# Two graph neural network layers with edge attention and layer normalisation

A Trainium2 kernel in raw Bass, and a series of changes to it. Each change is traced through the code, then its result is given.

The kernel keeps every engine on its own instruction stream and orders them with named semaphores. Weight chunks stream through `W_raw`; the scalar engine makes the high part `W_hi`, the vector engine or GpSimd makes the remainder `W_lo`, and the tensor engine multiplies both into `G0` and `G1` in PSUM. Edges from index `E_ST` on are sorted into tiles of 128, their keys go through a DRAM scratch into `key_rows`, and loops of gather, reduce and scatter over `NT` tiles build their attention logits. Counters such as `act_step`, `dve_step` and `pe_step` stand for positions in the stage lists, so a wait on a stage is a wait on its index plus one. Softmax, update, normalisation and the second layer follow, in part in buffers allocated after `regions.close()`.

## The inputs

The reference program's inputs, by name, type and shape:

~~~text
x: float32 [256, 1024]
src: int32 [8192]
dst: int32 [8192]
L0_gnn_W_hh: float32 [2048, 1024]
L0_gnn_b_hh: float32 [1024]
L0_gnn_W_oo: float32 [2048, 1024]
L0_gnn_b_oo: float32 [1024]
L0_gnn_W_ho: float32 [2048, 1024]
L0_gnn_b_ho: float32 [1024]
L0_gnn_W_a: float32 [1024, 1]
L0_gnn_b_a: float32 [1]
L0_gnn_W_hn: float32 [2048, 1024]
L0_gnn_b_hn: float32 [1024]
L0_gnn_W_on: float32 [2048, 1024]
L0_gnn_b_on: float32 [1024]
L1_gnn_W: float32 [1024, 1024]
L1_gnn_a: float32 [1, 2048]
~~~

## The kernel

This version passes the check below. Parts that the changes do not touch are left out, as marked.

~~~python
from contextlib import ExitStack
import concourse.bass as bass
from concourse import mybir
P = 128
N = 256
D = 1024
E = 8192
NH = 64
E_HH, E_OO = 128, 640
E_ST = E_HH + E_OO
E_HO = E - E_ST
JH = E_HO // P
JS = JH // 2
JO = E_OO // P
Q = 64
NC = (N // Q) ** 2
U = 4
NT = -(-(JH + NC - 1) // U) * U
TURNS = NT // U
LAG = 6
KC = D // P
NS = 4
NB = 4
SLOPE, EPS_L1, EPS_LN = 0.1, 1e-5, 1e-5
BIG = 3.0e38
# ... lines 26 to 30 left out
ALU = mybir.AluOpType
ACT = mybir.ActivationFunctionType
AX = mybir.AxisListType.X
AXY = mybir.AxisListType.XY
def gnn_two_layers(nc, x, src, dst, W_hh, b_hh, W_oo, b_oo, W_ho, b_ho, W_a, b_a, W_hn, b_hn, W_on, b_on,
                   L1_W, L1_a, out):
    ctx = ExitStack()
    with ctx:
        def sb(name, shape, dt=F32, stack=ctx):
            return stack.enter_context(nc.sbuf_tensor(name, shape, dt))
        def sem(name):
            return ctx.enter_context(nc.semaphore(name))
        x_nat = sb("x_nat", [P, 2, D])
        xT_hi = sb("xT_hi", [P, KC, N], F32R)
        xT_lo = sb("xT_lo", [P, KC, N], F32R)
        W_raw = sb("W_raw", [P, NS, 2, D])
# ... lines 47 to 71 left out
        junk = sb("junk", [P, 2, D], BF16)
        small = sb("small", [P, 64])
        eps_ln = sb("eps_ln", [P, 1])
        warm = sb("warm", [P, 4])
        ba_bc = sb("ba_bc", [P, 1])
        S_log = sb("S_log", [P, 3, 2, N])
        S_cnt = sb("S_cnt", [P, 3, 2, N])
        regions = ExitStack()
# ... lines 80 to 115 left out
        sort.close()
        key_rows = sb("key_rows", [P, 2, NT * P], U8, regions)
        x_both = sb("x_both", [P, KC, 2, 2, Q], F32R, regions)
        top_static = sb("top_static", [P, 2, N], F32, regions)
        regions.close()
        last = ExitStack()
        PT = sb("PT", [P, 2, N], F32, last)
# ... lines 123 to 127 left out
        h1 = sb("h1", [P, 2, D], F32, last)
        y1 = sb("y1", [P, 2, D], F32, last)
        y2 = sb("y2", [P, 2, D], F32, last)
        last.close()
        soft = junk[:, 0, :].bitcast(F32)
        key_dram = nc.dram_tensor("key_rows_scratch", [2, NT, P], U8, kind="Internal").ap()
        ps = ctx.enter_context(nc.psum_tensor("ps", [P, 4096], F32))
        G0, G1 = ps[:, 0:2048], ps[:, 2048:4096]
        def flat(T, a=0, b=KC):
            return T[:, a:b, :].rearrange("p c n -> p (c n)")
        def bank(b):
            return ps[:, b * 512:(b + 1) * 512]
        x_in = sem("x_in")
        edges_in = sem("edges_in")
        hh_rows_in = sem("hh_rows_in")
        st_rows_in = sem("st_rows_in")
        consts_in = sem("consts_in")
        biases_in = sem("biases_in")
        w_in = [sem(f"w_in{i}") for i in range(NS)]
        hi_made = sem("hi_made")
        lo_made = sem("lo_made")
        lo_pool = sem("lo_pool")
        chunk_used = sem("chunk_used")
        pool_done = sem("pool_done")
        dve_done = sem("dve_done")
        setup_done = sem("setup_done")
        pe_step = sem("pe_step")
        act_step = sem("act_step")
        dve_step = sem("dve_step")
        placed = sem("placed")
        keys_out = sem("keys_out")
        keys_back = sem("keys_back")
        st_oh = sem("st_oh")
        st_made = sem("st_made")
        dist_made = sem("dist_made")
        oh_made = sem("oh_made")
        keys_staged = sem("keys_staged")
        gathered = sem("gathered")
        reduced = sem("reduced")
        ones_made = sem("ones_made")
        last_made = sem("last_made")
        sc_made = sem("sc_made")
        quarter_hi = sem("quarter_hi")
        scattered = sem("scattered")
        both_made = sem("both_made")
        out_in = sem("out_in")
        stream = [("hh", W_hh, k) for k in range(0, 2 * KC, 2)]
        stream += [("oo", W_oo, k) for k in range(0, 2 * KC, 2)]
        stream += [("ho", W_ho, k) for k in range(0, 2 * KC, 2)]
        for k in range(0, 2 * KC, 2):
            stream += [("hn", W_hn, k), ("on", W_on, k)]
        stream += [("l1", L1_W, k) for k in range(0, KC, 2)]
        chunks = [(name, k + i) for name, _, k in stream for i in range(2)]
        turn = {key: n for n, key in enumerate(chunks)}
        END = {"hh": 16, "ooA": 24, "ooB": 32, "hoA": 40, "hoB": 48, "updx": 64, "upd": 80, "h1": 88}
        UX = END["hoB"] + 12
        def by_pool(n):
            return NB < n < END["hh"] and n % 3 == 2 or END["ooB"] + NB <= n < UX and n % 2 == 1                 or n >= UX and n % 4 == 3
        def lo_count(n, pool):
            return sum(by_pool(m) == pool for m in range(n + 1))
        PE_STAGES = ["xT", "ghT0", "ghT1", "totals", "perm0", "perm1", "keysT", "hoB_0", "PT", "zT0", "zT1", "q1", "x1T0", "x1T1", "h_0", "albc", "hp0", "hp1"]
        ACT_STAGES = ["xT", "ghT0", "ghT1", "ooA_hi", "ooB_hi0", "ooB_hi1", "soft", "zT0", "both0", "zT1", "both1", "q0_low", "q1_low",
                      "sd0", "x1_0", "sd1", "x1T0", "x1T1", "h1_0", "h1_1", "lrelu", "elu0", "elu1", "sd2", "out0",
                      "sd3"]
        DVE_STAGES = ["tot", "xT", "ghT0", "ghT1", "slots", "tiles0", "steer", "D_hh", "ooA_b", "ooA_lo", "ooB_lo", "key0",
# ... lines 193 to 195 left out
        def pe_at(s):
            return PE_STAGES.index(s) + 1
        def act_at(s):
            return ACT_STAGES.index(s) + 1
        def dve_at(s):
            return DVE_STAGES.index(s) + 1
        block = ctx.enter_context(nc.Block())
        @block.sync
        def _(sp):
            for k, v in enumerate((src, dst)):
                sp.dma_start(st_row[:, k, 0:E_HH], v[0:E_HH].partition_broadcast(P)).then_inc(hh_rows_in, 16)
            sp.dma_start(x_nat[:], x.rearrange("(h p) d -> p h d", p=P)).then_inc(x_in, 16)
            for n, (name, W, k) in enumerate(stream):
# ... lines 209 to 221 left out
        def _(pool):
            mine = [0]
            def link(ins):
                mine[0] += 1
                ins.then_inc(pool_done, 1)
                pool.wait_ge(pool_done, mine[0])
            ga = nc.gpsimd
            exact = dict(allow_small_or_imprecise_dtypes=True)
# ... lines 230 to 240 left out
            ga.memset(eps_ln[:], EPS_LN).then_inc(pool_done, 1)
            pool.wait_ge(pool_done, 11)
            mine[0] = 11
            link(ga.affine_select(out=ident[:], in_=ident[:], compare_op=ALU.not_equal, fill=1.0, base=0,
# ... lines 245 to 251 left out
            ga.nop().then_inc(setup_done, 1)
            pool.wait_ge(hh_rows_in, 32)
            for k in range(2):
                for h in range(2):
                    ga.tensor_scalar(st_ohT[:, k, h, :], st_row[:, k, 0:P], pcol[:, 1 + h:2 + h], None,
                                     ALU.is_equal).then_inc(st_oh, 1)
            def oo_onehots(t):
                if t >= 3:
                    pool.wait_ge(gathered, t - 2)
                for k in range(2):
                    edges_of = st_row[:, k, E_HH:E_ST].rearrange("p (m t) -> p t m", t=JO)[:, t - 1, :]
                    for h in range(2):
                        ga.tensor_scalar(st_ohTr[:, t % 2, k, h, :], edges_of, pcol[:, 1 + h:2 + h], None,
                                         ALU.is_equal).then_inc(st_oh, 1)
            def place(s):
                cols = slice(s * JS, (s + 1) * JS)
                if s == 0:
                    pool.wait_ge(dve_step, dve_at("slots"))
                    link(ga.tensor_tensor(pos_oh[:], slot_f[:, 1, cols].unsqueeze(2).broadcast_to([P, JS, P]),
                                          irow[:, 0:P].unsqueeze(1).broadcast_to([P, JS, P]), ALU.subtract))
                    link(ga.tensor_scalar(pos_oh[:], pos_oh[:], 0.0, None, ALU.is_equal))
                pool.wait_ge(dve_step, dve_at(f"tiles{s}"))
                for k in range(2):
                    ins = ga.tensor_tensor(tile_val[:, :, k, :], tile_oh[:],
                                           val[:, k, cols].unsqueeze(2).broadcast_to([P, JS, NT]), ALU.mult)
                    link(ins)
                ga.nop().then_inc(placed, 1)
            def lows(a, b):
                for n in range(a, b):
                    if by_pool(n):
                        pool.wait_ge(hi_made, n + 1)
                        ga.tensor_tensor(W_lo[:, n % NB, :], W_raw[:, n // 2 % NS, n % 2, :],
                                         W_hi[:, n % NB, :].bitcast(F32), ALU.subtract).then_inc(lo_pool, 1)
            pool.wait_ge(st_rows_in, 32)
            oo_onehots(1)
            oo_onehots(2)
            lows(0, END["hh"])
            place(0)
            oo_onehots(3)
# ... lines 291 to 293 left out
            def settle(n):
                ga.tensor_tensor(spare[0:1, n:n + 1], zero_b[0:1, 0:1], zero_b[0:1, 1:2], ALU.add)
            def ho_turn(i):
                first = isinstance(i, int)
                if not first:
                    pool.wait_ge(sc_made, 2 * U * i)
                pool.wait_ge(reduced, 1 + JO + U * (i + 1))
                if not first:
                    settle(0)
                ga.tensor_copy(keys_now[:], keys[:, 0:U, :] if first else keys[:, bass.ds(U * i, U), :])                   .then_inc(keys_staged, 1)
                pool.wait_ge(keys_staged, i + 1)
                for b in range(U):
                    if not first and b % 2 == 0:
                        pool.wait_ge(scattered, 1 + JO + U * (i - 1) + b + 2)
                        settle(1 + b)
                    ga.tensor_scalar(sc_r[:, b, 0, :], irow[:, 1:Q + 1], keys_now[:, b, 0:1],
                                     keys_now[:, b, 2:3], ALU.is_equal, ALU.mult).then_inc(sc_made, 1)
                    ga.tensor_scalar(sc_l[:, b, :], irow[:, 1:P + 1], keys_now[:, b, 1:2], None,
                                     ALU.is_equal).then_inc(sc_made, 1)
            lows(END["hh"], END["hoA"] + NB + 2)
            pool.wait_ge(dve_step, dve_at("key_u8"))
            pool.dma_start(key_dram.rearrange("k t m -> t k m"), key_u8[:]).then_inc(keys_out, 16)
            lows(END["hoA"] + NB + 2, END["hoA"] + NB + 4)
            pool.wait_ge(keys_out, 16)
            pool.dma_start(key_rows[:].rearrange("p k n -> p (k n)"),
                           key_dram.rearrange("k t m -> (k t m)").partition_broadcast(P)).then_inc(keys_back, 16)
            for q in range(2):
                for i, part in enumerate((xT_hi, xT_lo) if q == 0 else (xT_lo, xT_hi)):
                    ga.tensor_copy(x_both[:, :, q, i, :], part[:, :, q * Q:(q + 1) * Q]).then_inc(both_made, 1)
            lows(END["hoA"] + NB + 4, END["hoB"] + NB)
            ho_turn(0)
            with pool.Fori(1, TURNS - 1) as i:
                ho_turn(i)
            lows(END["hoB"] + NB, len(chunks))
        @block.scalar
        def _(act):
            sa = nc.scalar
            for k, v in enumerate((src, dst)):
                act.dma_start(edges[:, k, :], v[E_ST:E].rearrange("(p j) -> p j", p=P)).then_inc(edges_in, 16)
            for k, v in enumerate((src, dst)):
                act.dma_start(st_row[:, k, E_HH:], v[E_HH:E_ST].partition_broadcast(P)).then_inc(st_rows_in, 16)
            for k, v in enumerate((src, dst)):
                act.dma_start(st_col[:, k, 0:1], v[0:E_HH].rearrange("(p j) -> p j", p=P)).then_inc(consts_in, 16)
                act.dma_start(st_col[:, k, 1:], v[E_HH:E_ST].rearrange("(p j) -> p j", p=P)).then_inc(consts_in, 16)
            act.dma_start(wa_bc[:], W_a.rearrange("d o -> (d o)").partition_broadcast(P)).then_inc(consts_in, 16)
            act.dma_start(ba_bc[:], b_a.partition_broadcast(P)).then_inc(consts_in, 16)
            act.dma_start(bias_bc[:, 0, :], b_hh.partition_broadcast(P)).then_inc(biases_in, 16)
            act.dma_start(bias_bc[:, 1, :], b_oo.partition_broadcast(P)).then_inc(biases_in, 16)
            def high(n):
                act.wait_ge(w_in[n // 2 % NS], 16 * (n // 2 // NS + 1))
                if n >= NB:
                    act.wait_ge(chunk_used, n - NB + 1)
                sa.copy(W_hi[:, n % NB, :], W_raw[:, n // 2 % NS, n % 2, :]).then_inc(hi_made, 1)
            def highs(a, b):
                for n in range(a + NB, min(b + NB, len(chunks))):
                    high(n)
            act.wait_ge(pe_step, pe_at("xT"))
            sa.copy(flat(xT_hi), G0).then_inc(act_step, 1)
            for n in range(NB):
                high(n)
            for k in range(2):
                act.wait_ge(pe_step, pe_at(f"ghT{k}"))
                sa.copy(hh_hi[:, k, :, :].rearrange("p c n -> p (c n)"), G1[:, k * D:(k + 1) * D]).then_inc(act_step, 1)
            highs(0, END["ooA"])
            act.wait_ge(dve_step, dve_at("ooA_b"))
            sa.copy(Ao_tab[:, :, 0, :], G1.rearrange("p (h d) -> p h d", h=2)).then_inc(act_step, 1)
            highs(END["ooA"], END["ooB"] - 1)
            act.wait_ge(chunk_used, END["ooB"])
            for h in range(2):
                sa.copy(Bo_tab[:, h, 0, :], G0[:, h * D:(h + 1) * D]).then_inc(act_step, 1)
            act.wait_ge(dve_step, dve_at("D_hh"))
            act.dma_start(bias_bc[:, 0, :], b_ho.partition_broadcast(P)).then_inc(biases_in, 16)
            highs(END["ooB"] - 1, END["hoA"])
            def table_high(tab, acc, a, b):
                for q in range(a, b):
                    r = (q % 2) * Q
                    sa.copy(tab[0:Q, q, :], acc[r:r + Q, (q // 2) * D:(q // 2 + 1) * D]).then_inc(quarter_hi, 1)
            act.wait_ge(dve_step, dve_at("hoA_b"))
            table_high(A_tab, G1, 0, 4)
            for k in range(2):
                act.dma_start(bias_bc[:, k, :], L1_a[0, k * D:(k + 1) * D].partition_broadcast(P)) \
                   .then_inc(biases_in, 16)
            highs(END["hoA"], END["hoA"] + NB)
            act.wait_ge(pe_step, pe_at("hoB_0"))
            table_high(B_tab, G0, 0, 2)
            highs(END["hoA"] + NB, END["hoB"] - 1)
            act.wait_ge(chunk_used, END["hoB"])
            table_high(B_tab, G0, 2, 4)
            def distance(t, b):
                k = key_rows[:, :, t * P:(t + 1) * P] if isinstance(t, int) else key_rows[:, :, bass.ds(t * P, P)]
                sa.activation(oh_dist[:, b, :, :], k, ACT.Abs, bias=pcol[:, 3:4]).then_inc(dist_made, 1)
            def onehot(t, b):
                act.wait_ge(dist_made, t + 1)
                if not isinstance(t, int) or t >= 1:
                    act.wait_ge(oh_made, t)
                    act.wait_ge(gathered, JO + t - 1)
                sa.activation(oh[:, b, :, :], oh_dist[:, b, :, :], ACT.Relu, bias=1.0, scale=-1.0) \
                  .then_inc(oh_made, 1)
            act.wait_ge(keys_back, 16)
            distance(0, 0)
            onehot(0, 0)
            distance(1, 1)
            high(END["hoB"] + NB - 1)
            with act.Fori(1, NT // 2) as i:
                onehot(2 * i - 1, 1)
                distance(2 * i, 0)
                onehot(2 * i, 0)
                distance(2 * i + 1, 1)
            onehot(NT - 1, 1)
            act.wait_ge(gathered, JO + NT)
            act.dma_start(bn_bc[0:Q, 0, :], b_hn.partition_broadcast(Q)).then_inc(biases_in, 16)
            act.dma_start(bn_bc[Q:P, 0, :], b_on.partition_broadcast(Q)).then_inc(biases_in, 16)
            act.dma_start(bn_bc[:, 1, :], b_on.partition_broadcast(P)).then_inc(biases_in, 16)
            highs(END["hoB"], UX - NB)
            act.wait_ge(dve_step, dve_at("maxima"))
            for h in range(2):
                ins = sa.activation(S_log[:, :, h, :], S_log[:, :, h, :], ACT.Exp, bias=small[:, h:h + 1])
            ins.then_inc(act_step, 1)
            highs(UX - NB, UX)
            for s in range(2):
                act.wait_ge(pe_step, pe_at(f"zT{s}"))
                sa.copy(flat(zT_hi, 4 * s, 4 * s + 4), G0[:, 0:D]).then_inc(act_step, 1)
                act.wait_ge(act_step, act_at(f"zT{s}"))
                for q in range(2):
                    ins = sa.copy(z_both[:, 4 * s:4 * s + 4, q, q, :],
                                  zT_hi[:, 4 * s:4 * s + 4, q * Q:(q + 1) * Q])
                ins.then_inc(act_step, 1)
                highs(UX + 2 * s, UX + 2 * s + 2)
            highs(UX + 4, END["upd"] - 2)
            def deviation(h):
                sa.activation(warm[:, 2 + h:3 + h], small[:, 41 + 2 * h:42 + 2 * h], ACT.Sqrt, bias=eps_ln[:, 0:1])                   .then_inc(act_step, 1)
            def warm_up(func, to):
                sa.activation(warm[:, to:to + 1], eps_ln[:, 0:1], func)
            warm_up(ACT.Sqrt, 0)
            act.wait_ge(chunk_used, END["upd"] - 2)
            sa.copy(y2[0:Q, 0, :], G0[Q:P, D:2 * D]).then_inc(act_step, 1)
            act.wait_ge(pe_step, pe_at("q1"))
            sa.copy(y2[Q:P, 0, :], G1[0:Q, 0:D]).then_inc(act_step, 1)
            highs(END["upd"] - 2, END["upd"])
            def normalise_first_half(dest):
                sa.activation(dest, y1[:, 0, :], ACT.Identity, bias=small[:, 10:11], scale=small[:, 8:9])                   .then_inc(act_step, 1)
            act.wait_ge(dve_step, dve_at("var0"))
            deviation(0)
            act.wait_ge(dve_step, dve_at("scale0"))
            normalise_first_half(x1[:, 0, :])
            act.wait_ge(dve_step, dve_at("var1"))
            deviation(1)
            for h in range(2):
                act.wait_ge(pe_step, pe_at(f"x1T{h}"))
                sa.copy(xT_hi[:, :, h * P:(h + 1) * P], G0[:, h * D:(h + 1) * D].rearrange("p (c n) -> p c n", n=P))                   .then_inc(act_step, 1)
            highs(END["upd"], END["h1"])
            warm_up(ACT.Exp, 1)
            act.wait_ge(pe_step, pe_at("h_0"))
            sa.copy(h1[:, 0, :], G1[:, 0:D]).then_inc(act_step, 1)
            act.wait_ge(chunk_used, END["h1"])
            sa.copy(h1[:, 1, :], G1[:, D:2 * D]).then_inc(act_step, 1)
            act.wait_ge(dve_step, dve_at("lr"))
            sa.activation(PT[:], PT[:], ACT.Exp, scale=-1.0).then_inc(act_step, 1)
            for h in range(2):
                act.wait_ge(dve_step, dve_at(f"neg{h}"))
                sa.activation(y1[:, h, :], G1[:, h * D:(h + 1) * D], ACT.Relu, scale=small[:, 6 + h:7 + h])
                sa.activation(y2[:, h, :], y2[:, h, :], ACT.Exp).then_inc(act_step, 1)
            warm_up(ACT.Sqrt, 0)
            act.wait_ge(dve_step, dve_at("var2"))
            deviation(0)
            act.wait_ge(dve_step, dve_at("scale2"))
            normalise_first_half(y2[:, 0, :])
            act.wait_ge(dve_step, dve_at("var3"))
            deviation(1)
        @block.vector
        def _(dve):
            v = nc.vector
            mine = [0]
            def link(ins):
                mine[0] += 1
                ins.then_inc(dve_done, 1)
                dve.wait_ge(dve_done, mine[0])
            said = [0]
            def stage(name):
                assert DVE_STAGES[said[0]] == name, name
                said[0] += 1
                v.nop().then_inc(dve_step, 1)
            def low(n):
                if not by_pool(n):
                    dve.wait_ge(hi_made, n + 1)
                    v.tensor_tensor(W_lo[:, n % NB, :], W_raw[:, n // 2 % NS, n % 2, :],
                                    W_hi[:, n % NB, :].bitcast(F32), ALU.subtract).then_inc(lo_made, 1)
            def lows(a, b):
                for n in range(a, b):
                    low(n)
            dve.wait_ge(edges_in, 32)
            link(v.tensor_scalar(e_i[:, 0, :, :], edges[:], 6, None, ALU.logical_shift_right))
            link(v.tensor_scalar(e_i[:, 1, :, :], edges[:], Q - 1, None, ALU.bitwise_and))
            link(v.scalar_tensor_tensor(cls[:], e_i[:, 0, 0, :], 4.0, e_i[:, 0, 1, :], ALU.mult, ALU.add))
            link(v.tensor_scalar(val[:], e_i[:, 1, :, :], 1.0, None, ALU.add))
            dve.wait_ge(setup_done, 1)
            link(v.tensor_tensor(cls_oh[:], cls[:].unsqueeze(1).broadcast_to([P, NC, JH]),
                                 irow[:, 0:NC].unsqueeze(2).broadcast_to([P, NC, JH]), ALU.is_equal))
            link(v.tensor_tensor_scan(cum[:].rearrange("p c j -> p (c j)"), gate[:].rearrange("p c j -> p (c j)"),
                                      cls_oh[:].rearrange("p c j -> p (c j)"), 0.0, ALU.mult, ALU.add))
            link(v.tensor_copy(tot[:], cum[:, :, JH - 1]))
            stage("tot")
            dve.wait_ge(act_step, act_at("xT"))
            link(v.tensor_tensor(flat(xT_lo), G0, flat(xT_hi).bitcast(F32), ALU.subtract))
            stage("xT")
            lows(0, NB)
            for k in range(2):
                dve.wait_ge(act_step, act_at(f"ghT{k}"))
                link(v.tensor_tensor(hh_lo[:, k, :, :].rearrange("p c n -> p (c n)"), G1[:, k * D:(k + 1) * D],
                                     hh_hi[:, k, :, :].rearrange("p c n -> p (c n)").bitcast(F32), ALU.subtract))
                stage(f"ghT{k}")
            dve.wait_ge(pe_step, pe_at("totals"))
            pre, allc = bank(2)[:, 0:NC], bank(2)[:, NC:2 * NC]
            link(v.tensor_scalar(cwi[:, 0, :], allc, float(P - 1), None, ALU.add))
            link(v.tensor_scalar(cwi[:, 1, :], cwi[:, 0, :], 7, None, ALU.logical_shift_right))
            link(v.tensor_copy(cw[:, 0, :], cwi[:, 1, :]))
            link(v.memset(cw[:, 5, :], 1.0))
            link(v.tensor_tensor_scan(cw[:, 1, :], cw[:, 5, :], cw[:, 0, :], 0.0, ALU.mult, ALU.add))
            link(v.tensor_tensor(cw[:, 2, :], cw[:, 1, :], cw[:, 0, :], ALU.subtract))
            link(v.tensor_scalar(cw[:, 3, :], cw[:, 2, :], float(P), -1.0, ALU.mult, ALU.add))
            link(v.tensor_tensor(cw[:, 4, :], cw[:, 3, :], pre, ALU.add))
            low(NB)
            link(v.tensor_tensor(cum[:], cum[:], cw[:, 4, :].unsqueeze(2).broadcast_to([P, NC, JH]), ALU.add))
            link(v.tensor_tensor(cum[:], cum[:], cls_oh[:], ALU.mult))
            low(NB + 1)
            link(v.tensor_reduce(slot[:], cum[:].rearrange("p c j -> p j c"), AX, ALU.add))
            link(v.tensor_copy(slot_i[:, 0, :], slot[:]))
            link(v.tensor_scalar(slot_i[:, 1, :], slot_i[:, 0, :], 7, None, ALU.logical_shift_right))
            link(v.tensor_scalar(slot_i[:, 2, :], slot_i[:, 0, :], P - 1, None, ALU.bitwise_and))
            link(v.tensor_copy(slot_f[:], slot_i[:, 1:3, :]))
            stage("slots")
            lows(NB + 2, END["hh"] + NB)
            def tiles(s):
                link(v.tensor_tensor(tile_oh[:], slot_f[:, 0, s * JS:(s + 1) * JS].unsqueeze(2)
                                     .broadcast_to([P, JS, NT]), irow[:, 0:NT].unsqueeze(1)
                                     .broadcast_to([P, JS, NT]), ALU.is_equal))
                stage(f"tiles{s}")
            def places(s):
                link(v.tensor_tensor(pos_oh[:], slot_f[:, 1, s * JS:(s + 1) * JS].unsqueeze(2)
                                     .broadcast_to([P, JS, P]), irow[:, 0:P].unsqueeze(1)
                                     .broadcast_to([P, JS, P]), ALU.is_equal))
            def static_logit(t):
                if t == 0:
                    acc = G0[:, 0:D]
                    dve.wait_ge(chunk_used, END["hh"])
                    dve.wait_ge(biases_in, 32)
                    dve.wait_ge(consts_in, 96)
                    link(v.tensor_copy(st_colf[:], st_col[:]))
                    link(v.tensor_tensor(acc, acc, bias_bc[:, 0, :], ALU.add))
                else:
                    acc = G1[:, (t % 2) * D:(t % 2 + 1) * D]
                    dve.wait_ge(gathered, t)
                link(v.scalar_tensor_tensor(junk[:, 0, :], acc, 0.0, wa_bc[:], ALU.max, ALU.mult,
                                            accum_out=st_logit[:, t:t + 1]))
                v.nop().then_inc(reduced, 1)
            def split_logits(a, b):
                link(v.tensor_copy(part_b[:, 0, a:b], st_logit[:, a:b]))
                link(v.tensor_copy(part_f[:, 0, a:b], part_b[:, 0, a:b]))
                link(v.tensor_tensor(rest[:, a:b], st_logit[:, a:b], part_f[:, 0, a:b], ALU.subtract))
                link(v.tensor_copy(part_b[:, 1, a:b], rest[:, a:b]))
                link(v.tensor_copy(part_f[:, 1, a:b], part_b[:, 1, a:b]))
                link(v.tensor_tensor(part_f[:, 2, a:b], rest[:, a:b], part_f[:, 1, a:b], ALU.subtract))
            def static_operands(t):
                if t >= 1:
                    dve.wait_ge(scattered, t)
                v.tensor_scalar(st_scl[:], irow[:, 0:N], st_colf[:, 1, t:t + 1], None, ALU.is_equal)
                v.tensor_scalar(st_one[:], irow[:, 0:N], st_colf[:, 0, t:t + 1], None, ALU.is_equal)
                for r in range(3):
                    ins = v.tensor_scalar(st_scr[:, r, :], irow[:, 0:N], st_colf[:, 0, t:t + 1],
                                          part_f[:, r, t:t + 1], ALU.is_equal, ALU.mult)
                link(ins)
                v.nop().then_inc(st_made, 1)
            def take_sums(kind, logits, counts):
                C, L = (T[:, kind, :, :].rearrange("p h (q n) -> p (h q) n", q=counts.shape[1] // 2)
                        for T in (S_cnt, S_log))
                link(v.tensor_copy(C, counts))
                link(v.tensor_copy(L, logits))
            def mean_logits(kind):
                Cf, Lf = (T[:, kind, :, :].rearrange("p h n -> p (h n)") for T in (S_cnt, S_log))
                link(v.tensor_scalar(soft, Cf, 1.0, None, ALU.max))
                link(v.reciprocal(soft, soft))
                link(v.tensor_tensor(Lf, Lf, soft, ALU.mult))
                link(v.tensor_scalar(soft, Cf, 0.0, -BIG, ALU.is_equal, ALU.mult))
                link(v.scalar_tensor_tensor(Lf, Lf, ba_bc[:, 0:1], soft, ALU.add, ALU.add))
# ... lines 578 to 599 left out
            stage("steer")
            lows(END["hh"] + NB + 4, END["hh"] + NB + 6)
            dve.wait_ge(scattered, 1)
            take_sums(0, *(bank(b).rearrange("p (h n) -> p h n", h=2) for b in (2, 3)))
            stage("D_hh")
            lows(END["hh"] + NB + 6, END["ooA"] + NB)
            def add_bias(acc, k):
                for h in range(2):
                    link(v.tensor_tensor(acc[:, h * D:(h + 1) * D], acc[:, h * D:(h + 1) * D], bias_bc[:, k, :],
                                         ALU.add))
            def low_half(tab, acc, h):
                link(v.tensor_tensor(tab[:, h, 1, :], acc[:, h * D:(h + 1) * D],
                                     tab[:, h, 0, :].bitcast(F32), ALU.subtract))
            def low_quarter(tab, acc, before, a, b):
                for q in range(a, b):
                    r = (q % 2) * Q
                    dve.wait_ge(quarter_hi, before + q + 1)
                    link(v.tensor_tensor(tab[Q:P, q, :], acc[r:r + Q, (q // 2) * D:(q // 2 + 1) * D],
                                         tab[0:Q, q, :].bitcast(F32), ALU.subtract))
            dve.wait_ge(chunk_used, END["ooA"])
            add_bias(G1, 1)
            stage("ooA_b")
            dve.wait_ge(act_step, act_at("ooA_hi"))
            for h in range(2):
                low_half(Ao_tab, G1, h)
            stage("ooA_lo")
            lows(END["ooA"] + NB, END["ooB"] + NB - 1)
            for h in range(2):
                dve.wait_ge(act_step, act_at(f"ooB_hi{h}"))
                low_half(Bo_tab, G0, h)
            stage("ooB_lo")
            low(END["ooB"] + NB - 1)
# ... lines 632 to 643 left out
            for t in range(1, 1 + JO):
                low(END["ooB"] + NB + t - 1)
                static_operands(t)
            lows(END["ooB"] + NB + JO, END["hoA"] + NB - 1)
            dve.wait_ge(scattered, 1 + JO)
            take_sums(1, *(bank(b).rearrange("p (h n) -> p h n", h=2) for b in (0, 1)))
# ... lines 650 to 658 left out
            dve.wait_ge(chunk_used, END["hoA"])
            add_bias(G1, 0)
            stage("hoA_b")
            low_quarter(A_tab, G1, 0, 0, 4)
            stage("hoA_lo")
            low(END["hoA"] + NB)
            dve.wait_ge(pe_step, pe_at("keysT"))
            link(v.tensor_copy(key_u8[:].rearrange("t k m -> t (k m)"), bank(4)[0:NT, 0:2 * P]))
            stage("key_u8")
            lows(END["hoA"] + NB + 1, END["hoA"] + NB + 4)
            mean_logits(1)
            link(v.tensor_tensor(top_static[:], S_log[:, 0, :, :], S_log[:, 1, :, :], ALU.max))
            low_quarter(B_tab, G0, 4, 0, 2)
            lows(END["hoA"] + NB + 4, END["hoB"] + NB - 1)
            low_quarter(B_tab, G0, 4, 2, 4)
            stage("hoB_lo")
            def reduce_tile(t, b):
                acc = G1[:, (b % 2) * D:(b % 2 + 1) * D]
                dve.wait_ge(gathered, JO + 1 + t)
                v.scalar_tensor_tensor(junk[:, b % 2, :], acc, 0.0, wa_bc[:], ALU.max, ALU.mult,
                                       accum_out=keys[:, t:t + 1, 2] if isinstance(t, int) else
                                       keys[:, bass.ds(t, 1), 2]).then_inc(reduced, 1)
            def ones_tile(t, b, peeled):
                if not peeled or t >= U:
                    dve.wait_ge(scattered, 1 + JO + t - U + 1)
                v.tensor_scalar(sc_r[:, b, 1, :], irow[:, 1:Q + 1], keys[:, t:t + 1, 0] if peeled else
                                keys[:, bass.ds(t, 1), 0], None, ALU.is_equal).then_inc(ones_made, 1)
            for t in range(2 * U):
                reduce_tile(t, t % U)
                if t >= U:
                    ones_tile(t - U, t % U, True)
            low(END["hoB"] + NB - 1)
            with dve.Fori(2, TURNS) as i:
                for b in range(U):
# ... lines 693 to 701 left out
            dve.wait_ge(reduced, 1 + JO + NT)
            lows(END["hoB"] + NB, END["hoB"] + NB + 3)
            dve.wait_ge(scattered, 1 + JO + NT)
            take_sums(2, *(G0[:, 0:D].rearrange("p (g r n) -> p r g n", r=2, n=Q)[:, r, :, :] for r in range(2)))
            mean_logits(2)
            lows(END["hoB"] + NB + 3, END["hoB"] + NB + 6)
            link(v.tensor_tensor(top_static[:], top_static[:], S_log[:, 2, :, :], ALU.max))
            link(v.tensor_reduce(small[:, 2:4], top_static[:], AX, ALU.max))
            link(v.tensor_scalar(small[:, 0:2], small[:, 2:4], -1.0, None, ALU.mult))
            stage("maxima")
            lows(END["hoB"] + NB + 6, UX)
            dve.wait_ge(act_step, act_at("soft"))
            Lf, Cf = S_log[:].rearrange("p k h n -> p (k h n)"), S_cnt[:].rearrange("p k h n -> p (k h n)")
            link(v.tensor_tensor(Lf, Lf, Cf, ALU.mult))
            link(v.tensor_tensor(S_log[:, 0, :, :], S_log[:, 0, :, :], S_log[:, 1, :, :], ALU.add))
            link(v.tensor_tensor(S_log[:, 0, :, :], S_log[:, 0, :, :], S_log[:, 2, :, :], ALU.add))
            link(v.tensor_reduce(small[:, 4:6], S_log[:, 0, :, :], AX, ALU.add))
            link(v.tensor_scalar(small[:, 6:8], small[:, 4:6], 0.0, None, ALU.is_equal))
            link(v.tensor_tensor(small[:, 4:6], small[:, 4:6], small[:, 6:8], ALU.add))
            link(v.reciprocal(small[:, 6:8], small[:, 4:6]))
            for h in range(2):
                link(v.tensor_scalar(S_log[:, 0, h, :], S_log[:, 0, h, :], small[:, 6 + h:7 + h], None, ALU.mult))
            stage("P")
            lows(UX, UX + NB)
            dve.wait_ge(pe_step, pe_at("PT"))
            link(v.tensor_copy(PT[:].rearrange("p h n -> p (h n)"), bank(0)))
# ... lines 728 to 741 left out
            def statistics(h):
                for g in range(2):
                    link(v.bn_stats(small[:, 16 + 12 * h + 6 * g:22 + 12 * h + 6 * g], y1[:, h, g * 512:(g + 1) * 512]))
                link(v.bn_aggr(small[:, 40 + 2 * h:42 + 2 * h], small[:, 16 + 12 * h:28 + 12 * h]))
            def first_half_scale(deviation):
                dve.wait_ge(act_step, act_at(deviation))
                link(v.reciprocal(small[:, 8:9], warm[:, 2:3]))
                link(v.tensor_scalar(small[:, 10:11], small[:, 40:41], small[:, 8:9], -1.0, ALU.mult, ALU.mult))
            def normalise_second_half(dest, deviation):
                dve.wait_ge(act_step, act_at(deviation))
                link(v.reciprocal(small[:, 9:10], warm[:, 3:4]))
                link(v.tensor_scalar(dest, y1[:, 1, :], small[:, 42:43], small[:, 9:10], ALU.subtract, ALU.mult))
# ... lines 754 to 818 left out
        def _(pe):
            mm = nc.tensor.matmul
            said = [0]
            def stage(ins, name):
                assert PE_STAGES[said[0]] == name, name
                said[0] += 1
                ins.then_inc(pe_step, 1)
            def split_chunk(n):
                pe.wait_ge(lo_pool if by_pool(n) else lo_made, lo_count(n, by_pool(n)))
                return W_hi[:, n % NB, :], W_lo[:, n % NB, :]
            def dense(a, b, acc, hi, lo, blocks, first, end):
                for n in range(a, b):
                    W1, W0 = split_chunk(n)
                    for m in range(blocks):
                        for x_part, W_parts in ((hi, (W1, W0)), (lo, (W1,))):
                            for f in range(0, D, 512):
                                for W in W_parts:
                                    ins = mm(acc[:, m * D + f:m * D + f + 512], x_part(n - first, m), W[:, f:f + 512],
                                             start=(n == first and x_part is hi and W is W1),
                                             stop=(n == end - 1 and x_part is lo))
                    ins.then_inc(chunk_used, 1)
            def x_dense(a, b, acc, first=None, end=None):
                dense(a, b, acc, lambda c, m: xT_hi[:, c, m * P:(m + 1) * P],
                      lambda c, m: xT_lo[:, c, m * P:(m + 1) * P], 2, a if first is None else first,
                      b if end is None else end)
# ... lines 844 to 860 left out
            def open_bank(b):
                mm(bank(b), zero_b[0:1, 0:P], zero_b[0:1, :], start=True, stop=False, skip_group_check=True)
# ... lines 863 to 883 left out
            def scatter_static(t):
                logits, counts = (bank(2), bank(3)) if t == 0 else (bank(0), bank(1))
                pe.wait_ge(st_made, t + 1)
                for h in range(2):
                    for r in range(3):
                        mm(logits[:, h * N:(h + 1) * N], st_scl[:, h * P:(h + 1) * P], st_scr[:, r, :],
                           start=(t <= 1 and h == 0 and r == 0), stop=(t in (0, JO) and r == 2), skip_group_check=True)
                    ins = mm(counts[:, h * N:(h + 1) * N], st_scl[:, h * P:(h + 1) * P], st_one[:],
                             start=(t <= 1 and h == 0), stop=t in (0, JO), skip_group_check=True)
                ins.then_inc(scattered, 1)
# ... lines 894 to 899 left out
            def perm(s, dest):
                pe.wait_ge(placed, s + 1)
                for j in range(JS):
                    ins = mm(dest[:, 0:2 * NT], pos_oh[:, j, :], tile_val[:, j, :, :].rearrange("p k t -> p (k t)"),
                             start=(j == 0), stop=(j == JS - 1))
                stage(ins, f"perm{s}")
# ... lines 906 to 939 left out
            def load(t):
                row = steer[0:1, t, :] if isinstance(t, int) else                     steer[0:1, bass.ds(t, 1), :].rearrange("p t c -> p (t c)")
                return nc.values_load_multi_w_load_instructions(
                    row, engines=(mybir.EngineType.PE,), min_val=0, max_val=3 * D,
                    skip_runtime_bounds_check_because="columns by their making")[1]
            def gather(t, b, sq, dq):
                pe.wait_ge(oh_made, t + 1)
                if not isinstance(t, int):
                    pe.wait_ge(reduced, 1 + JO + t - 1)
                elif t >= 2:
                    pe.wait_ge(reduced, 1 + JO + t - 1)
                for k, (tab, q) in enumerate(((A_tab, sq), (B_tab, dq))):
                    for n in range(2):
                        ins = mm(G1[:, (b % 2) * D + n * 512:(b % 2) * D + (n + 1) * 512], oh[:, b % 2, k, :],
                                 tab[:].rearrange("p q d -> p (q d)")[:, n * 512:][:, bass.ds(q, 512)],
                                 start=(k == 0), stop=(k == 1))
                ins.then_inc(gathered, 1)
            def scatter(t, b, column):
                pe.wait_ge(ones_made, t + 1)
                if isinstance(t, int) and t >= NT - U:
                    pe.wait_ge(last_made, t - (NT - U) + 1)
                else:
                    pe.wait_ge(sc_made, 2 * (t + 1))
                ins = mm(G0[:, bass.ds(column.with_bounds(min_val=0, max_val=14 * Q), 2 * Q)], sc_l[:, b, :], sc_r[:, b, :, :].rearrange("p r n -> p (r n)"),
                         start=False, stop=False, skip_group_check=True)
                ins.then_inc(scattered, 1)
            def ho_turn(i):
                for b in range(U):
                    of_source, of_target, column = load(U * i + b)
                    gather(U * i + b, b, of_source, of_target)
                    if not isinstance(i, int) or U * i + b >= LAG:
                        scatter(U * i + b - LAG, (b - LAG) % U, column)
# ... lines 972 to 1051 left out
_INS = ['x', 'src', 'dst', 'L0_gnn_W_hh', 'L0_gnn_b_hh', 'L0_gnn_W_oo', 'L0_gnn_b_oo', 'L0_gnn_W_ho', 'L0_gnn_b_ho',
        'L0_gnn_W_a', 'L0_gnn_b_a', 'L0_gnn_W_hn', 'L0_gnn_b_hn', 'L0_gnn_W_on', 'L0_gnn_b_on', 'L1_gnn_W', 'L1_gnn_a']
def kernel(**inputs):
# ... lines 1055 to 1060 left out
    for name in _INS:
        a = _np.ascontiguousarray(inputs[name])
        arrays[f"in_{name}_dram"] = a
        args.append(nc.dram_tensor(f"in_{name}_dram", a.shape, _mybir.dt.from_np(a.dtype), kind="ExternalInput").ap())
    args.append(nc.dram_tensor("out_0_dram", (N, D), F32, kind="ExternalOutput").ap())
# ... lines 1066 to 1069 left out
~~~

## The check

Each version is built for the chip and then run in the instruction-level simulator with its race detector on. The run must end, and the outputs must be finite and agree with the reference within bounds. A version can fail by a data race (a PSUM bank conflict among them), a semaphore race, a deadlock, NaN or inf, wrong values, a read of memory that it has not written, or a refusal by the build. The simulator fills memory that was never written with NaN and refuses most reads of bytes that still belong to an earlier tile.

## Change 1, to the kernel above

~~~diff
--- before.py
+++ after.py
@@ -440,7 +440,8 @@
             deviation(1)
             for h in range(2):
                 act.wait_ge(pe_step, pe_at(f"x1T{h}"))
-                sa.copy(xT_hi[:, :, h * P:(h + 1) * P], G0[:, h * D:(h + 1) * D].rearrange("p (c n) -> p c n", n=P))                   .then_inc(act_step, 1)
+                sa.copy(xT_hi[:, :, h * P:(h + 1) * P], G0[:, h * D:(h + 1) * D].rearrange("p (c n) -> p c n", n=P)) \
+                    .then_inc(act_step, 1)
             highs(END["upd"], END["h1"])
             warm_up(ACT.Exp, 1)
             act.wait_ge(pe_step, pe_at("h_0"))
@@ -451,7 +452,8 @@
             sa.activation(PT[:], PT[:], ACT.Exp, scale=-1.0).then_inc(act_step, 1)
             for h in range(2):
                 act.wait_ge(dve_step, dve_at(f"neg{h}"))
-                sa.activation(y1[:, h, :], G1[:, h * D:(h + 1) * D], ACT.Relu, scale=small[:, 6 + h:7 + h])
+                sa.activation(y1[:, h, :], G1[:, h * D:(h + 1) * D], ACT.Relu, scale=small[:, 6 + h:7 + h]) \
+                    .then_inc(act_step, 1)
                 sa.activation(y2[:, h, :], y2[:, h, :], ACT.Exp).then_inc(act_step, 1)
             warm_up(ACT.Sqrt, 0)
             act.wait_ge(dve_step, dve_at("var2"))
@@ -496,8 +498,8 @@
             dve.wait_ge(act_step, act_at("xT"))
             link(v.tensor_tensor(flat(xT_lo), G0, flat(xT_hi).bitcast(F32), ALU.subtract))
             stage("xT")
-            lows(0, NB)
             for k in range(2):
+                lows(k * NB // 2, (k + 1) * NB // 2)
                 dve.wait_ge(act_step, act_at(f"ghT{k}"))
                 link(v.tensor_tensor(hh_lo[:, k, :, :].rearrange("p c n -> p (c n)"), G1[:, k * D:(k + 1) * D],
                                      hh_hi[:, k, :, :].rearrange("p c n -> p (c n)").bitcast(F32), ALU.subtract))
~~~

The change adds an `act_step` increment to each `ACT.Relu` activation into `y1`, rewraps one line, and splits the vector engine's `lows(0, NB)` into halves placed before the `ghT0` and `ghT1` steps. Two things are to be checked: whether `act_step` reaches each `act_at` value from `elu0` on only after that stage's work, and whether `lo_made` keeps its chunk order and cannot deadlock.

`act_at(s)` is the index in `ACT_STAGES` plus one: `lrelu` 21, `elu0` 22, `elu1` 23, `sd2` 24. After `ACT.Exp` on `PT`, `act_step` stands at 21. The loop over `h` now raises it twice per pass: 22 after `ACT.Relu` into `y1[:, 0, :]`, 23 after `ACT.Exp` on `y2[:, 0, :]`, then 24 and 25.

ACT never folds `y2` into `y1`; it goes on to wait for `var2`, and `statistics` reads `y1` on the vector engine. A wait there for `act_at("elu0")` opens at 22, while the `ACT.Exp` rewriting `y2[:, 0, :]` in place may be unfinished, and that count was what ordered the read behind it. `sd2` is also met early, by the second Relu, but it guards work that follows the ELU.

`by_pool(n)` is false for 0 to 3, so `lo_made` still rises in the order 0, 1, 2, 3. ACT issues `high(0)` to `high(3)` ahead of its `ghT0` wait, and `hh_hi` exists only after `ghT0`, so the printed lines show no circle. The unordered read of `y2` remains.

Verdict: it fails with a data race.

Result: the version failed with a data race.

~~~text
RaceCondition: Single-core race (core 0)
READ(y2) without proper synchronization with prior op WRITE(y2) which is Activation instruction #294, but this READ is only synchronized with Activation instructions through #293.
Prior Instruction I-755 : ACT Activation out=[dt.float32@y2_set:[[2048, 128], [1, 1024]]] in=[dt.float32@y2_set:[[2048, 128], [1, 1024]], 0, 1, 0] func=ActivationFunctionType.Exp  update:S[act_step]++1
[cut]
~~~

## Change 2, to the kernel above

~~~diff
--- before.py
+++ after.py
@@ -156,6 +156,7 @@
         dve_step = sem("dve_step")
         placed = sem("placed")
         keys_out = sem("keys_out")
+        first_keys_back = sem("first_keys_back")
         keys_back = sem("keys_back")
         st_oh = sem("st_oh")
         st_made = sem("st_made")
@@ -313,10 +314,11 @@
             lows(END["hh"], END["hoA"] + NB + 2)
             pool.wait_ge(dve_step, dve_at("key_u8"))
             pool.dma_start(key_dram.rearrange("k t m -> t k m"), key_u8[:]).then_inc(keys_out, 16)
+            pool.wait_ge(keys_out, 16)
+            for a, b in ((0, 2), (2, NT)):
+                pool.dma_start(key_rows[:, :, a * P:b * P],
+                               key_dram[:, a:b, :].rearrange("k t m -> k (t m)").partition_broadcast(P))                     .then_inc(keys_back if a else first_keys_back, 16)
             lows(END["hoA"] + NB + 2, END["hoA"] + NB + 4)
-            pool.wait_ge(keys_out, 16)
-            pool.dma_start(key_rows[:].rearrange("p k n -> p (k n)"),
-                           key_dram.rearrange("k t m -> (k t m)").partition_broadcast(P)).then_inc(keys_back, 16)
             for q in range(2):
                 for i, part in enumerate((xT_hi, xT_lo) if q == 0 else (xT_lo, xT_hi)):
                     ga.tensor_copy(x_both[:, :, q, i, :], part[:, :, q * Q:(q + 1) * Q]).then_inc(both_made, 1)
@@ -389,11 +391,12 @@
                     act.wait_ge(gathered, JO + t - 1)
                 sa.activation(oh[:, b, :, :], oh_dist[:, b, :, :], ACT.Relu, bias=1.0, scale=-1.0) \
                   .then_inc(oh_made, 1)
-            act.wait_ge(keys_back, 16)
+            act.wait_ge(first_keys_back, 16)
             distance(0, 0)
             onehot(0, 0)
             distance(1, 1)
             high(END["hoB"] + NB - 1)
+            act.wait_ge(keys_back, 16)
             with act.Fori(1, NT // 2) as i:
                 onehot(2 * i - 1, 1)
                 distance(2 * i, 0)
~~~

The change splits the load of `key_rows` into tiles 0 to 1 and the rest, signalled by `first_keys_back` and `keys_back`, and issues both before a pair of `lows` chunks. Two things are to be checked: whether every `distance` call reads only tiles whose semaphore has been awaited, and whether earlier uses of the bytes under `key_rows` have ended when the loads are issued.

`distance(t, b)` reads columns `t * P` to `(t + 1) * P` of `key_rows`. The first load writes columns 0 to 255 and raises `first_keys_back`; the second, with `a` equal to 2, writes the rest and raises `keys_back`. Each semaphore has one DMA, so 16 means that all of its bytes landed. `distance(0, 0)` and `distance(1, 1)` follow the wait on the first. The loop starts at `i` = 1, so it reads tiles 2 to 75 (`NT` is 76), behind the wait on the second. Both loads stand behind `pool.wait_ge(keys_out, 16)`, so the scratch is complete.

`key_rows` is allocated right after `sort.close()`. GpSimd waits for `key_u8` before it stores; the vector engine reaches that stage after `keysT`, which follows `perm0` and `perm1` in `PE_STAGES`. Matmuls complete in program order, so the permutation's reads are over. Both loads keep the waits on `key_u8` and `keys_out` that the single load had. The `lows` pair that now follows the loads covers chunks 46 and 47, of which GpSimd makes 47: it writes `W_lo` alone, and neither load depends on it.

Verdict: it passes the check.

Result: the version passed the check.

## Change 3, to the kernel above

~~~diff
--- before.py
+++ after.py
@@ -394,6 +394,7 @@
             onehot(0, 0)
             distance(1, 1)
             high(END["hoB"] + NB - 1)
+            act.wait_ge(keys_back, 16)
             with act.Fori(1, NT // 2) as i:
                 onehot(2 * i - 1, 1)
                 distance(2 * i, 0)
@@ -404,12 +405,11 @@
             act.dma_start(bn_bc[0:Q, 0, :], b_hn.partition_broadcast(Q)).then_inc(biases_in, 16)
             act.dma_start(bn_bc[Q:P, 0, :], b_on.partition_broadcast(Q)).then_inc(biases_in, 16)
             act.dma_start(bn_bc[:, 1, :], b_on.partition_broadcast(P)).then_inc(biases_in, 16)
-            highs(END["hoB"], UX - NB)
+            highs(END["hoB"], END["hoB"] + 6)
             act.wait_ge(dve_step, dve_at("maxima"))
             for h in range(2):
-                ins = sa.activation(S_log[:, :, h, :], S_log[:, :, h, :], ACT.Exp, bias=small[:, h:h + 1])
-            ins.then_inc(act_step, 1)
-            highs(UX - NB, UX)
+                sa.activation(S_log[:, :, h, :], S_log[:, :, h, :], ACT.Exp, bias=small[:, h:h + 1])                   .then_inc(act_step, 1)
+            highs(END["hoB"] + 6, UX)
             for s in range(2):
                 act.wait_ge(pe_step, pe_at(f"zT{s}"))
                 sa.copy(flat(zT_hi, 4 * s, 4 * s + 4), G0[:, 0:D]).then_inc(act_step, 1)
@@ -451,7 +451,7 @@
             sa.activation(PT[:], PT[:], ACT.Exp, scale=-1.0).then_inc(act_step, 1)
             for h in range(2):
                 act.wait_ge(dve_step, dve_at(f"neg{h}"))
-                sa.activation(y1[:, h, :], G1[:, h * D:(h + 1) * D], ACT.Relu, scale=small[:, 6 + h:7 + h])
+                sa.activation(y1[:, h, :], G1[:, h * D:(h + 1) * D], ACT.Relu, scale=small[:, 6 + h:7 + h])                   .then_inc(act_step, 1)
                 sa.activation(y2[:, h, :], y2[:, h, :], ACT.Exp).then_inc(act_step, 1)
             warm_up(ACT.Sqrt, 0)
             act.wait_ge(dve_step, dve_at("var2"))
~~~

The change repeats a `keys_back` wait, moves two `highs` chunks past the `maxima` wait, and increments `act_step` on both softmax `ACT.Exp` activations and each `ACT.Relu` into `y1`. Two things are to be checked: whether `act_step` reaches `act_at("soft")` and later values only after the named work, and whether `hi_made` covers every `lows` chunk the vector engine needs before `maxima`.

`act_at("soft")` is 7 and `act_at("zT0")` is 8. The two softmax `ACT.Exp` now raise `act_step` to 7 and 8. The wait for 7 opens after `h` = 0 only, yet just before it the vector engine runs `lows(END["hoB"] + NB + 6, UX)`: its chunk 58 needs `hi_made` at 59, and `high(58)` stands behind both Exps in ScalarE's strict FIFO, which the Trainium skill states. `S_log` is covered.

The wait for 8 has no such cover. It opens at the second Exp. ACT then makes chunks 58 to 63, waits for `pe_at("zT0")`, and only then writes `zT_hi` from `G0[:, 0:D]`, taking the count to 9. A reader held by `act_at("zT0")` is released before `zT_hi` has its first write, and ACT's own wait before the `z_both` copies is void. The Relu increments shift `elu0` onward too, but those stages come later.

`highs(END["hoB"], END["hoB"] + 6)` makes chunks 52 to 57, exactly those `lows` asks for before `maxima`. That place holds; `zT_hi` is read unwritten.

Verdict: it reads memory that it has not written, or goes out of bounds.

Result: the version read memory that it had not written, or went out of bounds.

~~~text
RuntimeError: Attempt to read data for sbuf tensor zT_hi (id: 75) accessed memory that's potentially conflicting with
  - A_tab (line 40, 
~~~
